# A change to a kernel

A Trainium2 kernel in raw Bass. Each change is traced through the code before it is run; then its result is given, and at the end why.

## The inputs

From the reference program:

~~~python
kernel_name = 'mk_conv_seq_d4_conv_nchw128_r2_38d5db'
~~~

The reference program's inputs, by name, type and shape:

~~~text
x: float32 [32, 64, 56, 56]
L0_conv_w1: float32 [64, 64, 3, 3]
L0_conv_gamma1: float32 [64]
L0_conv_beta1: float32 [64]
L0_conv_w2: float32 [64, 64, 3, 3]
L0_conv_gamma2: float32 [64]
L0_conv_beta2: float32 [64]
L1_conv_ln_g: float32 [64]
L1_conv_ln_b: float32 [64]
L1_conv_in_proj_w: float32 [64, 16]
L1_conv_conv_w: float32 [32, 4]
L1_conv_conv_b: float32 [32]
L1_conv_x_proj_w: float32 [33, 32]
L1_conv_dt_proj_w: float32 [32, 1]
L1_conv_dt_proj_b: float32 [32]
L1_conv_A_log: float32 [32, 16]
L1_conv_D: float32 [32]
L1_conv_out_proj_w: float32 [16, 32]
L2_conv_W1: float32 [32, 4, 64]
L2_conv_b1: float32 [32, 4]
L2_conv_W2: float32 [32, 4, 4, 3, 3]
L2_conv_b2: float32 [32, 4]
L2_conv_W3: float32 [32, 64, 4]
L2_conv_b3: float32 [32, 64]
L3_conv_k_td: float32 [9, 64, 64]
L3_conv_k_dt: float32 [9, 64, 64]
L3_conv_k_lr: float32 [9, 64, 64]
L3_conv_k_rl: float32 [9, 64, 64]
~~~

## The kernel

This version passes the check below. Parts that the changes do not touch are left out, as marked.

~~~python
from contextlib import ExitStack
import concourse.bass as bass
from concourse import mybir
ALU = mybir.AluOpType
ACT = mybir.ActivationFunctionType
F32 = mybir.dt.float32
BF16 = mybir.dt.bfloat16
F32R = mybir.dt.float32r
P = 128
C = 64
HC = 4
GR = 4
DI = 32
NS = 16
H = W = 56
HW = H * W
HALF = W // 2
PIX = H * HALF
KW = 9
# ... lines 20 to 37 stand in the diff
def columns(pack):
    at, out = 0, {}
    for name, n in pack:
        out[name] = (at, at + n)
        at += n
    return out, at
def build(nc, x, pack_a, pack_c, pack_d, pack_s, out):
    N = x.shape[0]
    PAIRS = N // 2
# ... lines 47 to 49 left out
    T = 448
    TR = T // W
    KT = HW // T
    ST = 2 * KT
    UN = 4 * GR
    GRP = N // 2
    CH = GRP // 2
    assert CH % 2 == 0
    ca, na = columns(PACK_A)
    cc, ncc = columns(PACK_C)
    cd, nd = columns(PACK_D)
# ... lines 61 to 66 stand in the diff
            return ctx.enter_context(nc.semaphore(name))
        def sb(stack, name, shape, dt=F32):
            return stack.enter_context(nc.sbuf_tensor(name, shape, dt))
        ps = ctx.enter_context(nc.psum_tensor("ps", [P, 8, 512], F32))
# ... lines 71 to 76 left out
            yin = sb(m, "yin", [P, 2, PIX])
            yout = sb(m, "yout", [P, 2, PIX])
            stats = sb(m, "stats", [P, N * QT, 6])
        with ExitStack() as m:
# ... lines 81 to 87 stand in the diff
            xsum = sb(m, "xsum", [P, T])
            xres = sb(m, "xres", [P, T])
            xcen = sb(m, "xcen", [P, T])
            xsq = sb(m, "xsq", [P, T])
# ... lines 92 to 99 left out
            dexp = sb(m, "dexp", [P, T])
            dln = sb(m, "dln", [P, T])
            dw = sb(m, "dw", [P, T])
            dq = sb(m, "dq", [P, T])
# ... lines 104 to 115 stand in the diff
            otile = sb(m, "otile", [P, 2, TR, HALF + 1])
        with ExitStack() as m:
            wd = sb(m, "wd", [P, nd])
            ws = sb(m, "ws", [P, ns])
            rmix = sb(m, "rmix", [P, 9, C + 1])
# ... lines 121 to 124 left out
            R = sb(m, "R", [P, GRP, PIX])
            pv = sb(m, "pv", [P, 2, 4, CH, HALF + 2 * PADS])
        phase_done = sem("phase_done")
        pack_in = sem("pack_in")
# ... lines 129 to 131 left out
        def conv_sems(s):
            return {n: sem(f"{s}_{n}") for n in (
                "weights_ready", "in_loaded0", "in_loaded1", "padded", "high", "split",
# ... lines 135 to 138 left out
        pads_zeroed = sem("pads_zeroed")
        S = {n: sem("c_" + n) for n in (
            "gates", "zeroed", "prep", "wdt_mm", "ready", "ln_loaded", "x_summed", "x_relu", "centred",
# ... lines 142 to 150 stand in the diff
        def vec_a(i):
            return wa[:, ca["vecs"][0] + i:ca["vecs"][0] + i + 1]
        def vec_c(i):
            return wc[:, cc["vecs"][0] + i:cc["vecs"][0] + i + 1]
        def wcs(name, i, n):
            a = cc[name][0] + i * n
            return wc[:, a:a + n]
# ... lines 158 to 160 left out
        def conv_pe(pe, s, layer):
            pe.wait_ge(s["weights_ready"], 1)
            with pe.Fori(0, PAIRS) as i:
                for b in range(2):
                    pe.wait_ge(s["split"], i * 2 + (b + 1))
                    for q in range(QT):
                        pe.wait_ge(s["psum_free"], i * 8 + b * QT + q + 1)
                        for kx in range(3):
                            for ab in range(2):
                                for part in range(2):
                                    mm = pe.matmul(ps[:, b * QT + q, 0:QN], signs[:, layer, kx * 2 + ab, :],
                                                   xparts[:, b, part, q * QR + ab:q * QR + ab + QR, kx:kx + W],
                                                   start=(kx + ab + part == 0), stop=(kx + ab + part == 4))
# ... lines 174 to 179 left out
        def split_low(v, s, n, b):
            v.wait_ge(s["high"], n + 1)
            v.tensor_tensor(xparts[:, b, 1, :, :], xpad[:, b, :, :], xparts[:, b, 0, :, :].bitcast(F32), ALU.subtract)\
                .then_inc(s["split"], 1)
        def conv_dve(v, s, ready, i, b, last=False):
            n = i * 2 + b
            for q in range(QT):
# ... lines 187 to 193 left out
                v.tensor_copy(yout[:, b, q * QN:(q + 1) * QN], ps[:, b * QT + q, 0:QN]).then_inc(s["out_ready"], 1)
                v.bn_stats(stats[:, i * 8 + (b * QT + q), :], ps[:, b * QT + q, 0:QN]).then_inc(s["psum_free"], 1)
# ... lines 196 to 203 left out
        def batch_stats(v, s, g0, scale, shift):
# ... lines 205 to 212 left out
            v.scalar_tensor_tensor(col(3), col(0), col(0), col(1), ALU.mult, ALU.add).then_inc(s["stat_mean"], 1)
            v.wait_ge(s["stat_halves"], 1)
            step(v.tensor_copy(col(4, 2), ps[:, 0, 0:2]))
            step(v.tensor_scalar(col(6), col(4), -1.0, None, ALU.mult))
            v.scalar_tensor_tensor(col(7), col(4), col(6), col(5), ALU.mult, ALU.add).then_inc(s["stat_var"], 1)
            v.wait_ge(s["stat_rstd"], 2)
            step(v.tensor_scalar(col(7), col(7), EPS, -0.5, ALU.add, ALU.mult))
            step(v.tensor_tensor(col(9), col(8), col(8), ALU.mult))
            step(v.tensor_scalar(col(9), col(9), col(7), 1.5, ALU.mult, ALU.add))
            step(v.tensor_tensor(col(8), col(8), col(9), ALU.mult))
            step(v.tensor_tensor(col(scale), vec_a(g0), col(8), ALU.mult))
            step(v.scalar_tensor_tensor(col(shift), col(scale), col(6), vec_a(g0 + 1), ALU.mult, ALU.add))
        def rstd_act(a, s):
# ... lines 226 to 228 left out
            a.activation(col(8), col(14), ACT.Exp, scale=-0.5).then_inc(s["stat_rstd"], 1)
        def halves_pe(pe, s):
            pe.wait_ge(s["stat_mean"], 1)
            pe.matmul(ps[:, 0, 0:2], wa[:, ca["halves"][0]:ca["halves"][1]], col(2, 2),
                      start=True, stop=True).then_inc(s["stat_halves"], 1)
# ... lines 234 to 240 stand in the diff
        AT = {}
        for t in range(ST):
            for name in TASKS:
                if not name.startswith("ln") or t == 0 or t >= 8:
# ... lines 245 to 251 stand in the diff
                self.tile = p * ST + t
                self.next = p * ST + (t + 1)
                self.next_u = UB[(t + 1) % ST]
                self.par = (t + 1) % 2
                ft = (t + 2) % ST
                self.far = p * ST + (t + 2)
                self.far_s, self.far_k, self.far_u = ft // KT, ft % KT, UB[ft]
                self.far_xn = (p + (t + 2) // ST) * KT + ft % KT + 1
                self.has_ln = t == 0 or t >= 8
                self.ln = p * KT + 6 if t == 0 else p * KT + (KT + t - 8)
                self.ln_k = 6 if t == 0 else t - 8
                self.ln_pair = p if t == 0 else (p + 1) % PAIRS
                self.ln_out = p * ST if t == 0 else p * ST + t
            def tmp(self, name):
                i = AT[(self.t, name)]
                return self.p * TMP + (i + BASE), (i + BASE) % 2
            def two_back(self, name):
                order = [n for n in TASKS if not n.startswith("ln") or self.has_ln]
                i = order.index(name) - 2
                if i < 0:
                    return order[i], self.next - 1 if order[i].startswith("bc") else self.far - 1
                back = order[i]
                return back, self.next if back.startswith("bc") else self.ln if back.startswith("ln") else self.far
        class Ahead:
            def __init__(self, k):
                self.k, self.ahead = k, True
                self.par, self.next, self.next_u = 0, 0, 0
# ... lines 279 to 286 left out
        def wait_bank(pe, st, name):
            back = st.two_back(name)
            if back is None:
# ... lines 290 to 296 stand in the diff
                pe.wait_ge(S["sz_ready"], n + 2)
            else:
                pe.wait_ge(S[{"u": "u_ready", "dt": "d_relu"}[back]], n + 1)
        def tmp_pe(pe, st, name, emit):
            n, bank = st.tmp(name)
            wait_bank(pe, st, name)
            emit(ps[:, TMP_BANK + bank, 0:T]).then_inc(S["tmp_done"], 1)
        def conv_tap(pe, st, k):
# ... lines 305 to 309 left out
            mm = pe.matmul(ps[:, TMP_BANK + bank, 0:T], wtap[:, st.far_s, k, :], xn[:, a:a + T],
# ... lines 311 to 313 left out
        def pe_task(pe, st, name):
            if name == "z":
                def emit(o):
                    a = st.far_k * T + 3
                    return pe.matmul(o, wcs("gate_in", st.far_s, P), xn[:, a:a + T], start=True, stop=True)
            elif name == "dt":
                pe.wait_ge(S["u_ready"], st.far + 1)
                def emit(o):
                    return pe.matmul(o, wdt[:, :], u[:, st.far_u, :], start=True, stop=True)
            elif name.startswith("bc"):
                def emit(o):
                    return pe.matmul(o, wcs("spread_bc", int(name[2:]), P), u[:, st.next_u, :], start=True, stop=True)
            elif name == "lnc":
                pe.wait_ge(S["x_relu"], st.ln + 1)
                def emit(o):
                    return pe.matmul(o, wcs("centre", 0, P), xres[:, :], start=True, stop=True)
            else:
                pe.wait_ge(S["squared"], st.ln + 1)
                def emit(o):
                    return pe.matmul(o, wcs("average", 0, P), xsq[:, :], start=True, stop=True)
            tmp_pe(pe, st, name, emit)
        def act_task(a, st, name):
            n, bank = st.tmp(name)
            src = ps[:, TMP_BANK + bank, 0:T]
            a.wait_ge(S["tmp_done"], n + 1)
            if name == "u":
                if not st.ahead:
                    a.wait_ge(S["y_gated"], st.tile + 2)
                a.activation(u[:, st.far_u, :], src, ACT.Silu, bias=vec_c(2)).then_inc(S["u_ready"], 1)
            elif name == "z":
                a.activation(sz[:, st.far_u, :], src, ACT.Silu).then_inc(S["sz_ready"], 1)
            elif name == "dt":
                if not st.ahead or st.k:
                    a.wait_ge(S["delta"], st.far)
                a.activation(dabs[:, :], src, ACT.Abs, bias=vec_c(3)).then_inc(S["d_abs"], 1)
                a.activation(drelu[:, :], src, ACT.Relu, bias=vec_c(3)).then_inc(S["d_relu"], 1)
                a.wait_ge(S["d_abs"], st.far + 1)
                a.activation(dexp[:, :], dabs[:, :], ACT.Exp, scale=-1.0).then_inc(S["d_exp"], 1)
                a.wait_ge(S["d_exp"], st.far + 1)
                a.activation(dln[:, :], dexp[:, :], ACT.Ln, bias=1.0).then_inc(S["d_ln"], 1)
                a.activation(dw[:, :], dexp[:, :], ACT.Identity, bias=1.0).then_inc(S["d_w"], 1)
                a.wait_ge(S["d_w"], st.far + 1)
                a.activation(dq[:, :], dw[:, :], ACT.Identity, bias=vec_c(4)).then_inc(S["d_q"], 1)
# ... lines 357 to 363 stand in the diff
                a.copy(xcen[:, :], src).then_inc(S["centred"], 1)
                a.activation(xsq[:, :], src, ACT.Square).then_inc(S["squared"], 1)
            else:
                a.activation(xvar[:, :], src, ACT.Ln, bias=vec_c(5)).then_inc(S["var_copied"], 1)
                a.wait_ge(S["var_copied"], st.ln + 1)
                a.activation(xrstd[:, :], xvar[:, :], ACT.Exp, scale=-0.5).then_inc(S["rstd"], 1)
        def ln_load(sp, st):
            if not (st.ahead and st.k == 0):
                sp.wait_ge(S["x_summed"], st.ln)
            a = st.ln_k * T
            for dst, src in ((lnx, x), (lny, y2)):
                v = src.rearrange("(g n) c h w -> g (n c) (h w)", n=2)
                sp.dma_start(dst[:, :], v[st.ln_pair, :, a:a + T]).then_inc(S["ln_loaded"], 16)
        def ln_sum(v, st):
            v.wait_ge(S["ln_loaded"], (st.ln + 1) * 32)
            if not (st.ahead and st.k == 0):
                v.wait_ge(S["x_relu"], st.ln)
            v.scalar_tensor_tensor(xsum[:, :], lny[:, :], col(SCALE2), lnx[:, :], ALU.mult, ALU.add)\
                .then_inc(S["x_summed"], 1)
        def ln_relu(a, st):
            a.wait_ge(S["x_summed"], st.ln + 1)
            if not (st.ahead and st.k == 0):
                a.wait_ge(S["centred"], st.ln)
            a.activation(xres[:, :], xsum[:, :], ACT.Relu, bias=col(SHIFT2)).then_inc(S["x_relu"], 1)
        def ln_scale(v, st):
            v.wait_ge(S["rstd"], st.ln + 1)
            if not (st.ahead and st.k == 0):
                v.wait_ge(S["xn_ready"], st.ln)
            v.scalar_tensor_tensor(xg[:, :], xcen[:, :], vec_c(0), xrstd[:, :], ALU.mult, ALU.mult)\
                .then_inc(S["scaled"], 1)
        def ln_shift(a, st):
            a.wait_ge(S["scaled"], st.ln + 1)
            if not st.ahead:
                a.wait_ge(S["out_mm"], st.ln_out + 2)
            k = st.ln_k * T + 3
            a.activation(xn[:, k:k + T], xg[:, :], ACT.Identity, bias=vec_c(1)).then_inc(S["xn_ready"], 1)
        def delta_log(g, st):
            if not st.ahead:
                g.wait_ge(S["delta"], st.next)
            g.wait_ge(S["d_q"], st.next + 1)
            g.tensor_tensor(ds2[:, :], dexp[:, :], dq[:, :], ALU.subtract).then_inc(S["d_s2"], 1)
            g.wait_ge(S["d_s2"], st.next + 1)
            g.tensor_tensor(ds1[:, :], dln[:, :], ds2[:, :], ALU.add).then_inc(S["d_s1"], 1)
        def delta_min(v, st):
            v.wait_ge(S["d_s1"], st.next + 1)
# ... lines 409 to 479 stand in the diff
            v.wait_ge(S["exp_done"], n + 3)
# ... lines 481 to 501 stand in the diff
                mm = pe.matmul(ps[DI * grp:DI * (grp + 1), Y_BANK, 0:T], wcs("reduce_n", b, DI),
                               prod[:, (b * GR + grp) % 8, :], start=False, stop=(b == 3))
            mm.then_inc(S["y_summed"], 1)
        def gate(v, tile, ub):
            v.wait_ge(S["y_summed"], tile * 4 + 8)
            v.wait_ge(S["out_mm"], tile + 2)
            v.wait_ge(S["sz_ready"], tile + 2)
            v.tensor_tensor(yg[:, :], ps[:, Y_BANK, 0:T], sz[:, ub, :], ALU.mult).then_inc(S["y_gated"], 1)
        def project_out(pe, tile, s, k):
            pe.wait_ge(S["y_gated"], tile + 3)
            pe.wait_ge(S["out_evac"], tile * 2 + 3)
            for odd, lo in ((1, 0), (0, C)):
                o = ps[lo:lo + C, O_BANK, 0:T // 2]
                pe.matmul(o, wcs("proj_out", 0, C), yg[:, odd:T:2], start=True, stop=False)
                mm = pe.matmul(o, wcs("residual", s, C), xn[:, 3 + k * T + odd:3 + k * T + T:2], start=False, stop=True)
            mm.then_inc(S["out_mm"], 1)
        def evacuate(a, tile, par, n_before):
            a.wait_ge(S["out_mm"], tile + 3)
            a.wait_ge(S[f"out_stored{par}"], n_before * 16 + 16)
            for half, slot in ((0, 1), (1, 0)):
                src = ps[C * half:C * half + C, O_BANK, 0:T // 2].rearrange("p (r j) -> p r j", j=HALF)
                a.copy(otile[C * half:C * half + C, par, :, slot:slot + HALF], src).then_inc(S["out_evac"], 1)
        def store(sp, tile, par, img, k):
            sp.wait_ge(S["out_evac"], tile * 2 + 5)
            sp.dma_start(x3[img, :, k * TR:(k + 1) * TR, :], otile[:, par, :, :]).then_inc(S[f"out_stored{par}"], 16)
        def ended(p, t):
            tile = p * ST + (t - 1)
            tt = (t - 1) % ST
            par = tt % 2
            before = p * KT + (t // 2 if par else (t - 1) // 2)
            img = (p * 2 + (N - 1)) % N if t == 0 else p * 2 + tt // KT
# ... lines 533 to 536 left out
        def scan_loops(e, body, columns_start=lambda: None):
            for d in range(4):
                lo, hi = steps_of(d)
# ... lines 540 to 560 left out
        def _(sp):
            sp.dma_start(wa[:, :], pack_a).then_inc(pack_in, 16)
            sp.wait_ge(pads_zeroed, 1)
            def load_x(i, b):
                im = i * 2 + b
                rows = x[im].rearrange("c (r two) w -> c r two w", two=2)
                sp.dma_start(xpad[0:C, b, 1:HALF + 1, 1:W + 1], rows[:, :, 1, :]).then_inc(sa[f"in_loaded{b}"], 16)
                sp.dma_start(xpad[C:P, b, 0:HALF, 1:W + 1], rows[:, :, 0, :]).then_inc(sa[f"in_loaded{b}"], 16)
            load_x(0, 0)
            load_x(0, 1)
            with sp.Fori(0, PAIRS - 1) as i:
                for b in range(2):
                    sp.wait_ge(sa["split"], i * 2 + (b + 1))
# ... lines 574 to 580 left out
                    sp.dma_start(yin[:, b, :], y1[i * 2 + (2 + b)]).then_inc(sbm[f"in_loaded{b}"], 16)
            barrier(sp, 2)
            sp.dma_start(wc[:, :], pack_c).then_inc(pack_in, 16)
# ... lines 584 to 598 stand in the diff
            sp.wait_ge(S["out_stored0"], (before + 1) * 16)
            barrier(sp, 3)
            sp.dma_start(wd[:, :], pack_d).then_inc(pack_in, 16)
# ... lines 602 to 608 left out
        def _(pe):
# ... lines 610 to 616 left out
            pe.matmul(ps[:, 0, 0:P], wcs("dt_rows", 0, P)[0:HC, :], wcs("dt_rows", 1, P)[0:HC, :],
                      start=True, stop=True).then_inc(S["wdt_mm"], 1)
            pe.wait_ge(S["ready"], 4)
            for k in range(6):
                st = Ahead(k)
                pe_task(pe, st, "lnc")
                pe_task(pe, st, "lnv")
# ... lines 624 to 630 stand in the diff
                conv_tap(pe, st, k)
            pe_task(pe, st, "z")
# ... lines 633 to 652 stand in the diff
                            elif name.startswith("sum"):
                                sum_states(pe, st.tile, int(name[3:]), UB[t])
                            elif name.startswith("tap"):
                                conv_tap(pe, st, int(name[3:]))
                            elif st.has_ln or not name.startswith("ln"):
                                pe_task(pe, st, name)
            tile, ub, s, k, par, before, img = ended(PAIRS, 0)
# ... lines 660 to 664 left out
            for tap in range(9):
                mm = pe.matmul(ps[:, tap // 5, (tap % 5) * (C + 1):(tap % 5 + 1) * (C + 1)],
# ... lines 667 to 671 left out
            for tap in range(9):
                for half in range(2):
                    pe.matmul(ps[C * half:C * half + C, 2 + tap // 5, (tap % 5) * C:(tap % 5 + 1) * C],
                              rmix[:, tap, 0:C], w3, start=True, stop=True)
            for half in range(2):
                o = slice(C * half, C * half + C)
                pe.matmul(ps[o, 4, 0:9], w3, rmix[:, :, C:C + 1].rearrange("p a b -> p (a b)"), start=True, stop=True)
                pe.matmul(ps[o, 5, 0:1], w3, wd[:, cd["b2"][0]:cd["b2"][1]], start=True, stop=False)
                mm = pe.matmul(ps[o, 5, 0:1], wd[:, cd["b3"][0]:cd["b3"][1]], wd[:, cd["ones"][0]:cd["ones"][1]],
# ... lines 681 to 683 left out
            with pe.Fori(0, 2) as g:
                for ch in range(2):
                    pe.wait_ge(D[f"row{ch}"], g * 220 + 1)
                pe.sem_inc(D["gates"], 1)
# ... lines 688 to 709 left out
                def columns_start():
                    for ch in range(2):
                        pe.wait_ge(D[f"copied{ch}"], g * COPIES + 85)
                    pe.sem_inc(D["gates"], 1)
                scan_loops(pe, body, columns_start)
        @block.scalar
        def _(a):
# ... lines 717 to 731 left out
            def norm(i, b, first):
                a.wait_ge(sbm[f"in_loaded{b}"], (i + 1) * 16)
                if not first:
                    a.wait_ge(sbm["split"], i * 2 + (b - 1))
                for half, slot in ((0, 1), (1, 0)):
                    o = slice(C * half, C * half + C)
                    a.activation(xpad[o, b, slot:slot + HALF, 1:W + 1],
                                 yin[o, b, :].rearrange("p (r w) -> p r w", w=W), ACT.Relu,
                                 bias=bn[o, SHIFT1:SHIFT1 + 1], scale=bn[o, SCALE1:SCALE1 + 1]).then_inc(sbm["padded"], 1)
# ... lines 741 to 760 left out
            a.activation(nega[:, :], wcs("a_log", 0, UN), ACT.Exp).then_inc(S["prep"], 1)
            a.wait_ge(S["prep"], 1)
            a.activation(nega[:, :], nega[:, :], ACT.Copy, scale=-1.0).then_inc(S["ready"], 1)
            a.wait_ge(S["ready"], 4)
            for k in range(6):
                st = Ahead(k)
                ln_relu(a, st)
                act_task(a, st, "lnc")
                act_task(a, st, "lnv")
                ln_shift(a, st)
            for k in range(2):
# ... lines 772 to 774 left out
                act_task(a, st, "z")
                a.preload_act_table_set("natural_log_exp_and_others")
                act_task(a, st, "dt")
# ... lines 778 to 785 stand in the diff
                for t in range(ST):
                    st = Step(p, t)
                    tile, ub, s, k, par, before, img = ended(p, t)
                    for j in range(UN):
                        decay(a, *unit(st, j + LEAD["decay"]))
                        for name in ACT_AT.get(j, ()):
                            if name == "silu":
# ... lines 793 to 800 stand in the diff
                                if st.has_ln:
                                    ln_relu(a, st)
                            elif name == "shift":
                                if st.has_ln:
                                    ln_shift(a, st)
                            elif st.has_ln or not name.startswith("ln"):
                                act_task(a, st, name)
            tile, ub, s, k, par, before, img = ended(PAIRS, 0)
            evacuate(a, tile, par, before)
            barrier(a, 3)
            with a.Fori(0, 2) as g:
                for ch in range(2):
                    a.wait_ge(D["evacuated"], (g + 1) * GRP * QT + 8)
                    a.copy(pv[:, ch, 0, :, PADS:PADS + HALF], R[:, ch * CH:(ch + 1) * CH, 0:HALF])\
                        .then_inc(D[f"copied{ch}"], 1)
                def body(d, m, mi, half):
                    r = position(d, m)
                    for ch in range(2):
                        im = slice(ch * CH, (ch + 1) * CH)
                        new = pv[:, ch, mi % 4, :, PADS:PADS + HALF]
                        if d == 0:
                            a.wait_ge(D[f"row{ch}"], g * 220 + m + 1)
                            a.copy(R[:, im, bass.ds(r * HALF, HALF)], new).then_inc(D[f"copied{ch}"], 1)
                        elif d == 1:
# ... lines 825 to 842 left out
                        if mi == 110:
                            a.wait_ge(D[f"copied{ch}"], g * COPIES + 56 + 28)
                            src = R[:, im, :].rearrange("p n (j w) -> p n j w", w=W)
                            a.copy(pv[:, ch, 3, :, PADS:PADS + HALF], src[:, :, :, 0]).then_inc(D[f"copied{ch}"], 1)
                scan_loops(a, body)
                for ch in range(2):
                    a.wait_ge(D[f"copied{ch}"], (g + 1) * COPIES)
                    a.sem_inc(D["gates"], 1)
                    with a.Fori(0, CH) as n:
                        for half in range(2):
                            rows = out[g * GRP + n + ch * CH].rearrange("c (r two) w -> c r two w", two=2)
                            a.dma_start(rows[:, :, 1 - half, :],
                                        R[C * half:C * half + C, n + ch * CH, :].rearrange("p (r w) -> p r w", w=W))\
# ... lines 856 to 859 left out
        def _(v):
            v.memset(xpad[:, :, :, :], 0.0).then_inc(pads_zeroed, 1)
            v.sem_inc(sa["psum_free"], 8)
            v.sem_inc(sbm["psum_free"], 8)
            for b in range(2):
                v.sem_inc(sa[f"stored{b}"], 16)
                v.sem_inc(sbm[f"stored{b}"], 16)
            v.sem_inc(sa["conv_done"], 4)
            v.sem_inc(sbm["conv_done"], 4)
# ... lines 869 to 876 left out
            v.memset(otile[:, :, :, :], 0.0)
            v.memset(hs[:, :, :], 0.0).then_inc(S["ready"], 1)
            v.wait_ge(pack_in, 32)
# ... lines 880 to 886 stand in the diff
            v.sem_inc(S["exp_done"], 2)
# ... lines 888 to 894 stand in the diff
            for k in range(6):
                st = Ahead(k)
                ln_sum(v, st)
# ... lines 898 to 905 stand in the diff
                for t in range(ST):
                    st = Step(p, t)
                    tile, ub, s, k, par, before, img = ended(p, t)
                    for j in range(UN):
                        drive(v, *unit(st, j + LEAD["drive"]))
                        scan(v, st, j)
# ... lines 912 to 919 stand in the diff
                                if st.has_ln:
                                    ln_sum(v, st)
                            elif st.has_ln:
                                ln_scale(v, st)
            tile, ub, s, k, par, before, img = ended(PAIRS, 0)
            gate(v, tile, ub)
            barrier(v, 3)
            v.memset(xpad3[:, :, :, :], 0.0).then_inc(D["zeroed"], 1)
            v.sem_inc(D["conv_done"], 8)
            v.sem_inc(D["stored0"], 16)
            v.sem_inc(D["stored1"], 16)
            v.sem_inc(D["row0"], 1)
            v.sem_inc(D["row1"], 1)
# ... lines 933 to 940 left out
            step(v.tensor_copy(rmix[:, 0:5, :], ps[:, 0, 0:5 * (C + 1)].rearrange("p (t c) -> p t c", c=C + 1)))
            step(v.tensor_copy(rmix[:, 5:9, :], ps[:, 1, 0:4 * (C + 1)].rearrange("p (t c) -> p t c", c=C + 1)))
            v.wait_ge(D["prep_mm"], 2)
            lo, hi = slice(0, C), slice(C, P)
            def tap(part, ky, kx):
                i = ky * 3 + kx
                return ps[part, 2 + i // 5, (i % 5) * C:(i % 5 + 1) * C]
# ... lines 948 to 973 left out
            v.sem_inc(D["evacuated"], 8)
            v.sem_inc(D["bias_ready"], 1)
            bm = bmap[:, :, :].rearrange("p h j -> p (h j)")
            with v.Fori(0, 2) as g:
                for ch in range(2):
                    v.wait_ge(D[f"stored{ch}"], g * CH * 32 + 16)
                    v.sem_inc(D["gates"], 1)
# ... lines 981 to 1012 left out
                def columns_start():
                    for ch in range(2):
                        v.wait_ge(D[f"copied{ch}"], g * COPIES + 85)
                    v.sem_inc(D["gates"], 1)
                scan_loops(v, body, columns_start)
        @block.gpsimd
        def _(g):
# ... lines 1020 to 1038 left out
def pack(np, parts, layout):
    cols, n = columns(layout)
    out = np.zeros((P, n), np.float32)
    for name, a in parts.items():
        lo, hi = cols[name]
        out[:a.shape[0], lo:hi] = a.reshape(a.shape[0], hi - lo)
    return out
def pair_blocks(np, w, rows):
    o = np.zeros((2, C, 3, 2, 2, C), np.float32)
# ... lines 1048 to 1050 left out
    return o.reshape(P, 6 * P)
def scan_blocks(np, k):
    o = np.zeros((2, C, KS, 2, C), np.float32)
# ... lines 1054 to 1059 left out
    return o.reshape(P, KS * P)
def lay_out(np, a):
    eye = np.eye(C, dtype=np.float32)
    two = lambda v: np.concatenate([v, v])[:, None]
    c1, c2 = a["L0_conv_w1"].transpose(2, 3, 1, 0), a["L0_conv_w2"].transpose(2, 3, 1, 0)
    pa = pack(np, {
        "conv1": pair_blocks(np, c1, 0), "conv2": pair_blocks(np, c2, 0),
        "halves": np.tile(eye / 2, (2, 2)),
        "vecs": np.concatenate([two(a[f"L0_conv_{n}"]) for n in ("gamma1", "beta1", "gamma2", "beta2")]
# ... lines 1069 to 1100 stand in the diff
    mean = block.reshape(P, P)
    res = np.zeros((2, C, 2, C), np.float32)
    for s in range(2):
        res[s, :, s] = eye
# ... lines 1105 to 1117 stand in the diff
    pd = pack(np, {
        "w1b1": np.concatenate([a["L2_conv_W1"].reshape(P, C), a["L2_conv_b1"].reshape(P, 1)], 1),
        "w2": w2.reshape(P, 9 * P), "w3": a["L2_conv_W3"].transpose(0, 2, 1).reshape(P, C),
        "ident": np.tile(eye, (2, 1)), "b3": a["L2_conv_b3"], "ones": np.ones((P, 1), np.float32),
        "b2": a["L2_conv_b2"].reshape(P, 1)}, PACK_D)
    psc = pack(np, {"scan": np.concatenate([scan_blocks(np, a[f"L3_conv_k_{n}"]) for n in ("td", "dt", "lr", "rl")], 1)},
               PACK_S)
    return {"x": np.ascontiguousarray(a["x"]), "pack_a": pa, "pack_c": pc, "pack_d": pd, "pack_s": psc}
def kernel(**inputs):
# ... lines 1127 to 1132 left out
    aps = [nc.dram_tensor(f"in_{n}", v.shape, _mybir.dt.float32, kind="ExternalInput").ap() for n, v in arrays.items()]
    out = nc.dram_tensor("out_0", arrays["x"].shape, _mybir.dt.float32, kind="ExternalOutput").ap()
# ... lines 1135 to 1137 left out
~~~

## The check

Each version is built for the chip and then run in the instruction-level simulator with its race detector on. The run must end, and the outputs must be finite and agree with the reference within bounds. A version can fail by a data race, a semaphore race, a deadlock, NaN or inf, wrong values, a read of memory that it has not written, or a refusal by the build. The simulator fills memory that was never written with NaN and refuses most reads of bytes that still belong to an earlier tile. The race detector takes semaphore waits and drains, with what follows from them, as order. Queue order serves between TensorE's matmuls and transposes, except in the row-tile case below; on another engine it does not order a compute instruction's write after an earlier compute instruction's read, whatever the distance. It also counts as data races, when nothing orders them, two engines on one PSUM bank and 32-partition quadrant, reads included; two matmuls from different row tiles of one tiling mode into one bank and quadrant; and two Pool instructions in which different Q7 cores both read or both write the same 16 partitions, the cores being counted from each operand's start partition. A wait on an engine's compute instruction covers its earlier compute instructions. Most reads of SBUF or PSUM bytes last written under another tensor's name are refused, padding included.

## Change 1, to the kernel above

~~~diff
--- before.py
+++ after.py
@@ -20,18 +20,19 @@
 KS = 5
 PADS = 2
 EPS = 1e-5
-PE_AT = {0: ["bc0", "last3"], 3: ["bc1"], 5: ["lnc"], 7: ["sum0"], 8: ["project", "lnv"], 10: ["tap0", "tap2"],
+PE_AT = {0: ["last3"], 1: ["b"], 3: ["bc1"], 5: ["project", "lnc"], 8: ["sum0", "lnv"], 10: ["tap0", "tap2"],
          12: ["tap1"], 13: ["tap3", "sum1", "z", "dt"], 14: ["sum2"]}
-ACT_AT = {1: ["bc0"], 2: ["relu"], 4: ["bc1"], 5: ["cast0"], 7: ["cast1"], 8: ["lnc"], 11: ["lnv"],
-          12: ["shift", "evacuate"], 14: ["silu", "u", "z", "exp"], 15: ["dt"]}
-DVE_AT = {0: ["add_x"], 3: ["min", "gate"], 6: ["rest0"], 8: ["rest1"], 10: ["scale"]}
+ACT_AT = {2: ["relu"], 4: ["bc1"], 6: ["evacuate"], 8: ["lnc"], 11: ["lnv"],
+          12: ["shift"], 14: ["silu", "u", "z", "exp"], 15: ["dt"]}
+DVE_AT = {0: ["add_x"], 3: ["min", "gate"], 10: ["scale"]}
 POOL_AT = {0: ["delta_log", "delta_u"]}
-LEAD = {"du": 2, "delta": 3, "decay": 2, "drive": 1}
+LEAD = {"decay": 4, "drive": 1}
+SLOTS = 8
 TASKS = [{"tap0": "u"}.get(n, n) for j in range(16) for n in PE_AT.get(j, ())
          if n[:2] in ("bc", "ln", "z", "dt") or n == "tap0"]
 PACK_A = [("conv1", 6 * P), ("conv2", 6 * P), ("halves", P), ("vecs", 5)]
 PACK_C = [("conv_in", 2 * P), ("gate_in", 2 * P), ("taps", 4 * P), ("spread_bc", 2 * P),
-          ("select_d", 4 * P), ("reduce_n", 4 * DI), ("skip", P), ("proj_out", C), ("residual", 2 * C),
+          ("reduce_n", 4 * DI), ("skip", P), ("proj_out", C), ("residual", 2 * C),
           ("centre", P), ("average", P), ("dt_rows", 2 * P), ("vecs", 6), ("a_log", 16)]
 PACK_D = [("w1b1", C + 1), ("w2", 9 * P), ("w3", C), ("ident", C), ("b3", C), ("ones", 1), ("b2", 1)]
 PACK_S = [("scan", 4 * KS * P)]
@@ -61,6 +62,7 @@
     cs, ns = columns(PACK_S)
     y1 = nc.dram_tensor("y1_pairs", (N, P, PIX), F32, kind="Internal").ap()
     y2 = nc.dram_tensor("y2_nchw", (N, C, H, W), F32, kind="Internal").ap()
+    copies = nc.dram_tensor("delta_and_du", (2, P, 2, T), F32, kind="Internal").ap()
     x3 = nc.dram_tensor("x3_column_pairs", (N, P, H, HALF + 1), F32, kind="Internal").ap()
     with ExitStack() as ctx:
         def sem(name):
@@ -81,7 +83,6 @@
             wc = sb(m, "wc", [P, ncc])
             wtap = sb(m, "wtap", [P, 2, 4, P])
             wdt = sb(m, "wdt", [P, P])
-            seld = sb(m, "seld", [P, 4, P], BF16)
             nega = sb(m, "nega", [P, UN])
             lnx = sb(m, "lnx", [P, T])
             lny = sb(m, "lny", [P, T])
@@ -104,12 +105,9 @@
             ds1 = sb(m, "ds1", [P, T])
             ds2 = sb(m, "ds2", [P, T])
             dlt = sb(m, "dlt", [P, 2, T])
-            rest = sb(m, "rest", [P, 2, T])
-            parts = sb(m, "parts", [P, 2, 3, T], BF16)
-            stack = sb(m, "stack", [96, 2, 2, GR, T], BF16)
-            bsp = sb(m, "bsp", [P, 2, 2, T])
+            spread = sb(m, "spread", [P, SLOTS, 2, T])
+            csp = sb(m, "csp", [P, 2, T])
             da = sb(m, "da", [P, 8, T])
-            dbu = sb(m, "dbu", [P, 8, T])
             hs = sb(m, "hs", [P, UN, T])
             prod = sb(m, "prod", [P, 8, T])
             yg = sb(m, "yg", [P, T])
@@ -142,9 +140,9 @@
             "squared", "var_copied", "rstd", "scaled", "xn_ready",
             "tmp_done", "u_ready", "sz_ready", "d_abs", "d_relu", "d_exp", "d_ln", "d_w", "d_q",
             "d_s1", "d_s2", "d_min", "delta", "delta_u",
-            "cast", "rest", "split", "stacked",
-            "bc_ready", "d_spread", "du_spread", "exp_done", "dbu_done", "scan_done", "prod_done",
+            "dlt_stored", "b_ready", "c_ready", "exp_done", "dbu_done", "scan_done", "prod_done",
             "y_summed", "y_gated", "out_mm", "out_evac", "out_stored0", "out_stored1")}
+        spread_in = [sem(f"c_spread_in{i}") for i in range(SLOTS)]
         D = {n: sem("d_" + n) for n in (
             "loaded0", "loaded1", "zeroed", "gates", "prep_mm", "prep_v", "bias_ready", "conv_done", "evacuated",
             "mm0", "mm1", "row0", "row1", "copied0", "copied1", "stored0", "stored1")}
@@ -234,7 +232,7 @@
         sa["store_steps"], sbm["store_steps"] = 16, 32
         UB = [0, 1, 2, 0, 1, 2, 0, 1, 2, 3, 0, 1, 2, 3]
         assert len(UB) == ST
-        BC = ["bc0", "bc1"]
+        BC = ["bc1"]
         AHEAD = [(n, k) for k in range(6) for n in ("lnc", "lnv")] + [(n, 0) for n in ["u", "z", "dt"] + BC] + \
             [(n, 1) for n in ("u", "z", "dt")]
         BASE = len(AHEAD)
@@ -245,7 +243,14 @@
                     AT[(t, name)] = len(AT)
         TMP = len(AT)
         assert TMP % 2 == 0
-        D_BANK, DU_BANK, TMP_BANK, Y_BANK, O_BANK = 0, 2, 4, 6, 7
+        DBU_BANK, B_BANK, TMP_BANK, Y_BANK, O_BANK = 0, 3, 5, 7, 7
+        ROUND = ST * UN
+        def dbu_bank(st, j):
+            return DBU_BANK + (st.t * UN + j) % 3
+        def dbu_bank_back(st, j):
+            i = st.t * UN + j
+            back = [m for m in range(i - 5, i) if (m % ROUND) % 3 == i % 3]
+            return i - back[-1]
         class Step:
             def __init__(self, p, t):
                 self.p, self.t, self.ahead = p, t, False
@@ -290,7 +295,7 @@
                 return
             back, n = back
             if back.startswith("bc"):
-                pe.wait_ge(S["bc_ready"], n * 2 + int(back[2:]) + 1)
+                pe.wait_ge(S["c_ready"], n + 1)
             elif back.startswith("ln"):
                 pe.wait_ge(S["squared" if back == "lnc" else "var_copied"], n + 1)
             elif back == "z":
@@ -357,7 +362,7 @@
             elif name.startswith("bc"):
                 if not st.ahead:
                     a.wait_ge(S["prod_done"], st.tile * UN + UN)
-                a.copy(bsp[:, st.par, int(name[2:]), :], src).then_inc(S["bc_ready"], 1)
+                a.copy(csp[:, st.par, :], src).then_inc(S["c_ready"], 1)
             elif name == "lnc":
                 if not (st.ahead and st.k == 0):
                     a.wait_ge(S["scaled"], st.ln)
@@ -409,71 +414,47 @@
             v.tensor_tensor(ds1[:, :], ds1[:, :], dexp[:, :], ALU.min).then_inc(S["d_min"], 1)
         def delta_times_u(g, st):
             if not st.ahead:
-                g.wait_ge(S["split"], st.next)
+                g.wait_ge(S["dlt_stored"], st.next * 16)
                 g.wait_ge(S["delta_u"], st.next)
             g.wait_ge(S["d_min"], st.next + 1)
             g.tensor_tensor(dlt[:, 0, :], ds1[:, :], drelu[:, :], ALU.add).then_inc(S["delta"], 1)
             g.wait_ge(S["delta"], st.next + 1)
             g.wait_ge(S["u_ready"], st.next + 1)
             g.tensor_tensor(dlt[:, 1, :], dlt[:, 0, :], u[:, st.next_u, :], ALU.mult).then_inc(S["delta_u"], 1)
-        def cast_part(a, st, part):
-            if part == 0:
-                a.wait_ge(S["delta_u"], st.next + 1)
-                if not st.ahead:
-                    a.wait_ge(S["stacked"], st.next * 192)
-                src = dlt[:, :, :]
-            else:
-                a.wait_ge(S["rest"], st.next + 1)
-                src = rest[:, :, :]
-            a.copy(parts[:, :, part, :], src).then_inc(S["cast"], 1)
-        def rest_of(v, st, part):
-            v.wait_ge(S["cast"], st.next * 2 + part + 1)
-            if part == 0:
-                v.tensor_tensor(rest[:, :, :], dlt[:, :, :], parts[:, :, 0, :], ALU.subtract).then_inc(S["rest"], 1)
-            else:
-                v.tensor_tensor(parts[:, :, 2, :], rest[:, :, :], parts[:, :, 1, :], ALU.subtract)\
-                    .then_inc(S["split"], 1)
-        def stack_parts(sp, st):
+        def b_states(pe, st):
+            pe.wait_ge(S["u_ready"], st.next + 1)
             if not st.ahead:
-                sp.wait_ge(S["du_spread"], (st.next - 1) * UN + 1)
-                sp.sem_inc(S["gates"], 1)
-            for part in range(3):
-                if part < 2:
-                    sp.wait_ge(S["cast"], st.next * 2 + (part + 1))
-                else:
-                    sp.wait_ge(S["split"], st.next + 1)
-                for grp in range(GR):
-                    sp.dma_start(stack[DI * part:DI * (part + 1), st.par, :, grp, :],
-                                 parts[DI * grp:DI * (grp + 1), :, part, :]).then_inc(S["stacked"], 16)
+                pe.wait_ge(S["dbu_done"], st.tile * UN + 2)
+            pe.matmul(ps[:, B_BANK + st.par, 0:T], wcs("spread_bc", 0, P), u[:, st.next_u, :], start=True, stop=True)\
+                .then_inc(S["b_ready"], 1)
+        def store_delta(sp, st):
+            sp.wait_ge(S["delta_u"], st.next + 1)
+            sp.dma_start(copies[st.par], dlt[:, :, :]).then_inc(S["dlt_stored"], 16)
+            sp.wait_ge(S["dlt_stored"], st.next * 16 + 16)
+            sp.sem_inc(S["gates"], 1)
+        def load_spread(sp, tile, par, j):
+            b, grp = j // GR, j % GR
+            n = tile * UN + j
+            sp.wait_ge(S["scan_done"], n + 1)
+            lo = DI * grp + 8 * b
+            src = copies[par, lo:lo + 8].rearrange("r a t -> r (a t)").partition_broadcast(NS)
+            sp.dma_start(spread[:, j % SLOTS, :, :], src).then_inc(spread_in[j % SLOTS], 16)
         def unit(st, j):
             return (st, j) if j < UN else (Step(st.p, st.t + 1) if st.t + 1 < ST else Step(st.p + 1, 0), j - UN)
-        def spread_delta(pe, st, j):
-            b, grp = j // GR, j % GR
-            if j == 0:
-                pe.wait_ge(S["stacked"], (st.tile + 1) * 192)
-            pe.wait_ge(S["exp_done"], st.tile * UN + j + 1)
-            pe.matmul(ps[:, D_BANK + j % 2, 0:T], seld[0:96, b, :], stack[:, st.t % 2, 0, grp, :],
-                      start=True, stop=True).then_inc(S["d_spread"], 1)
-        def spread_du(pe, st, j):
-            b, grp = j // GR, j % GR
-            if j == 0:
-                pe.wait_ge(S["stacked"], (st.tile + 1) * 192)
-            pe.wait_ge(S["dbu_done"], st.tile * UN + j + 1)
-            pe.matmul(ps[:, DU_BANK + j % 2, 0:T], seld[0:96, b, :], stack[:, st.t % 2, 1, grp, :],
-                      start=True, stop=True).then_inc(S["du_spread"], 1)
+        def wait_spread(e, st, j):
+            e.wait_ge(spread_in[j % SLOTS], st.tile * (UN // SLOTS * 16) + (j // SLOTS + 1) * 16)
         def decay(a, st, j):
             n = st.tile * UN + j
-            a.wait_ge(S["d_spread"], n + 2)
+            wait_spread(a, st, j)
             a.wait_ge(S["scan_done"], n + 1)
-            a.activation(da[:, j % 8, :], ps[:, D_BANK + j % 2, 0:T], ACT.Exp, scale=nega[:, j:j + 1])\
+            a.activation(da[:, j % 8, :], spread[:, j % SLOTS, 0, :], ACT.Exp, scale=nega[:, j:j + 1])\
                 .then_inc(S["exp_done"], 1)
         def drive(v, st, j):
-            n = st.tile * UN + j
-            v.wait_ge(S["du_spread"], n + 2)
+            wait_spread(v, st, j)
             if j == 0:
-                v.wait_ge(S["bc_ready"], st.tile * 2 + 1)
-            v.wait_ge(S["scan_done"], n + 1)
-            v.tensor_tensor(dbu[:, j % 8, :], ps[:, DU_BANK + j % 2, 0:T], bsp[:, st.t % 2, 0, :],
+                v.wait_ge(S["b_ready"], st.tile + 1)
+            v.wait_ge(S["scan_done"], st.tile * UN + (j + 9 - dbu_bank_back(st, j)))
+            v.tensor_tensor(ps[:, dbu_bank(st, j), 0:T], spread[:, j % SLOTS, 1, :], ps[:, B_BANK + st.t % 2, 0:T],
                             ALU.mult).then_inc(S["dbu_done"], 1)
         def scan(v, st, j):
             n = st.tile * UN + j
@@ -481,21 +462,22 @@
             v.wait_ge(S["dbu_done"], n + 3)
             v.wait_ge(S["prod_done"], n + 1)
             first = st.t % KT == 0
-            v.tensor_tensor_scan(hs[:, j, :], da[:, j % 8, :], dbu[:, j % 8, :],
+            v.tensor_tensor_scan(hs[:, j, :], da[:, j % 8, :], ps[:, dbu_bank(st, j), 0:T],
                                  0.0 if first else hs[:, j, T - 1:T], ALU.mult, ALU.add)\
                 .then_inc(S["scan_done"], 1)
         def times_c(g, st, j):
             n = st.tile * UN + j
             g.wait_ge(S["scan_done"], n + 9)
             if j == 0:
-                g.wait_ge(S["bc_ready"], st.tile * 2 + 2)
+                g.wait_ge(S["c_ready"], st.tile + 1)
             if j % GR == 0:
                 g.wait_ge(S["y_summed"], st.tile * 4 + j // GR + 3)
-            g.tensor_tensor(prod[:, j % 8, :], hs[:, j, :], bsp[:, st.t % 2, 1, :], ALU.mult)\
+            g.tensor_tensor(prod[:, j % 8, :], hs[:, j, :], csp[:, st.t % 2, :], ALU.mult)\
                 .then_inc(S["prod_done"], 1)
         def sum_states(pe, tile, b, ub=None):
             if b == 0:
                 pe.wait_ge(S["y_gated"], tile + 2)
+                pe.wait_ge(S["out_evac"], tile * 2 + 3)
                 pe.matmul(ps[:, Y_BANK, 0:T], wcs("skip", 0, P), u[:, ub, :], start=True, stop=False)
             for grp in range(GR):
                 pe.wait_ge(S["prod_done"], tile * UN + b * GR + grp + 17)
@@ -584,15 +566,22 @@
             for k in range(6):
                 ln_load(sp, Ahead(k))
             st = Ahead(0)
-            stack_parts(sp, st)
+            store_delta(sp, st)
+            for j in range(SLOTS):
+                load_spread(sp, 0, 0, j)
             with sp.Fori(0, PAIRS) as p:
                 for t in range(ST):
                     st = Step(p, t)
                     tile, ub, s, k, par, before, img = ended(p, t)
                     if st.has_ln:
                         ln_load(sp, st)
-                    stack_parts(sp, st)
-                    store(sp, tile, par, img, k)
+                    for j in range(SLOTS, UN):
+                        load_spread(sp, st.tile, t % 2, j)
+                        if j == 13:
+                            store(sp, tile, par, img, k)
+                    store_delta(sp, st)
+                    for j in range(SLOTS):
+                        load_spread(sp, st.next, st.par, j)
             tile, ub, s, k, par, before, img = ended(PAIRS, 0)
             store(sp, tile, par, N - 1, k)
             sp.wait_ge(S["out_stored1"], (before + 2) * 16)
@@ -624,7 +613,10 @@
             st = Ahead(0)
             for k in range(4):
                 conv_tap(pe, st, k)
-            for name in ["z", "dt"] + BC:
+            for name in ["z", "dt"]:
+                pe_task(pe, st, name)
+            b_states(pe, st)
+            for name in BC:
                 pe_task(pe, st, name)
             st = Ahead(1)
             for k in range(4):
@@ -633,20 +625,15 @@
             pe_task(pe, st, "dt")
             for b in range(3):
                 sum_states(pe, -1, b, UB[-1])
-            for j in range(max(LEAD["delta"], LEAD["du"])):
-                if j < LEAD["du"]:
-                    spread_du(pe, Step(0, 0), j)
-                if j < LEAD["delta"]:
-                    spread_delta(pe, Step(0, 0), j)
             with pe.Fori(0, PAIRS) as p:
                 for t in range(ST):
                     st = Step(p, t)
                     tile, ub, s, k, par, before, img = ended(p, t)
                     for j in range(UN):
-                        spread_du(pe, *unit(st, j + LEAD["du"]))
-                        spread_delta(pe, *unit(st, j + LEAD["delta"]))
                         for name in PE_AT.get(j, ()):
-                            if name == "project":
+                            if name == "b":
+                                b_states(pe, st)
+                            elif name == "project":
                                 project_out(pe, tile, s, k)
                             elif name == "last3":
                                 sum_states(pe, tile, 3)
@@ -778,8 +765,6 @@
                 if k == 0:
                     for name in BC:
                         act_task(a, st, name)
-                    for part in range(2):
-                        cast_part(a, st, part)
             for j in range(LEAD["decay"]):
                 decay(a, Step(0, 0), j)
             with a.Fori(0, PAIRS) as p:
@@ -793,8 +778,6 @@
                                 a.preload_act_table_set("silu_and_others")
                             elif name == "exp":
                                 a.preload_act_table_set("natural_log_exp_and_others")
-                            elif name.startswith("cast"):
-                                cast_part(a, st, int(name[4]))
                             elif name == "evacuate":
                                 evacuate(a, tile, par, before)
                             elif name == "relu":
@@ -880,7 +863,6 @@
             for s in range(2):
                 for k in range(4):
                     ins = v.tensor_tensor(wtap[:, s, k, :], wcs("conv_in", s, P), wcs("taps", k, P), ALU.mult)
-            v.tensor_copy(seld[:, :, :], wc[:, cc["select_d"][0]:cc["select_d"][1]].rearrange("p (b m) -> p b m", m=P))
             v.wait_ge(S["wdt_mm"], 1)
             v.tensor_copy(wdt[:, :], ps[:, 0, 0:P]).then_inc(S["ready"], 1)
             v.wait_ge(S["ready"], 4)
@@ -888,7 +870,7 @@
             v.sem_inc(S["dbu_done"], 2)
             v.sem_inc(S["scan_done"], 8)
             v.sem_inc(S["prod_done"], 16)
-            for name in ("d_spread", "du_spread", "y_gated", "out_mm", "sz_ready", "out_evac"):
+            for name in ("y_gated", "out_mm", "sz_ready", "out_evac"):
                 v.sem_inc(S[name], 1)
             for par in range(2):
                 v.sem_inc(S[f"out_stored{par}"], 16)
@@ -898,8 +880,6 @@
                 ln_scale(v, st)
             st = Ahead(0)
             delta_min(v, st)
-            for part in range(2):
-                rest_of(v, st, part)
             for j in range(LEAD["drive"]):
                 drive(v, Step(0, 0), j)
             with v.Fori(0, PAIRS) as p:
@@ -912,8 +892,6 @@
                         for name in DVE_AT.get(j, ()):
                             if name == "min":
                                 delta_min(v, st)
-                            elif name.startswith("rest"):
-                                rest_of(v, st, int(name[4]))
                             elif name == "gate":
                                 gate(v, tile, ub)
                             elif name == "add_x":
@@ -1069,32 +1047,30 @@
                                + [np.full((P, 1), EPS, np.float32)], 1)}, PACK_A)
     ip = a["L1_conv_in_proj_w"]
     cm = C // HC
-    n8 = DI // GR
-    by_group = lambda v: v.reshape((GR, n8) + v.shape[1:])
-    conv_in, gate_in = (np.zeros((2, HC, cm, 2, GR, HC, n8), np.float32) for _ in range(2))
-    out_w = np.zeros((GR, HC, n8, HC, cm), np.float32)
-    bc = np.zeros((GR, HC, n8, 2, HC, 2, NS), np.float32)
-    dtr = np.zeros((HC, 2, GR, HC, n8), np.float32)
+    by_group = lambda v: v.reshape((GR, 4, 2) + v.shape[1:])
+    conv_in, gate_in = (np.zeros((2, HC, cm, 2, GR, 4, HC, 2), np.float32) for _ in range(2))
+    out_w = np.zeros((GR, 4, HC, 2, HC, cm), np.float32)
+    bc = np.zeros((GR, 4, HC, 2, 2, NS, HC, 2), np.float32)
+    dtr = np.zeros((HC, 2, GR, 4, HC, 2), np.float32)
     xp = a["L1_conv_x_proj_w"]
     for c in range(HC):
         for s in range(2):
-            conv_in[s, c, :, s, :, c, :] = by_group(ip[:DI]).transpose(2, 0, 1)
-            gate_in[s, c, :, s, :, c, :] = by_group(ip[DI:]).transpose(2, 0, 1)
-        out_w[:, c, :, c, :] = by_group(np.ascontiguousarray(a["L1_conv_out_proj_w"].T))
+            conv_in[s, c, :, s, :, :, c] = by_group(ip[:DI]).transpose(3, 0, 1, 2)
+            gate_in[s, c, :, s, :, :, c] = by_group(ip[DI:]).transpose(3, 0, 1, 2)
+        out_w[:, :, c, :, c, :] = by_group(np.ascontiguousarray(a["L1_conv_out_proj_w"].T))
         for i in range(2):
-            bc[:, c, :, i, c] = by_group(np.ascontiguousarray(xp[1 + NS * i:1 + NS * (i + 1)].T))[:, :, None, :]
-        dtr[c, 0, :, c] = by_group(xp[0])
-        dtr[c, 1, :, c] = by_group(a["L1_conv_dt_proj_w"][:, 0])
-    place = lambda v: np.broadcast_to(by_group(v)[:, None], (GR, HC, n8) + v.shape[1:]).reshape((P,) + v.shape[1:])
+            bc[:, :, c, :, i, :, c] = by_group(np.ascontiguousarray(xp[1 + NS * i:1 + NS * (i + 1)].T))[..., None]
+        dtr[c, 0, :, :, c] = by_group(xp[0])
+        dtr[c, 1, :, :, c] = by_group(a["L1_conv_dt_proj_w"][:, 0])
+    place = lambda v: np.broadcast_to(by_group(v)[:, :, None], (GR, 4, HC, 2) + v.shape[1:]).reshape((P,) + v.shape[1:])
     four = lambda v: place(v)[:, None]
-    sel_d = np.zeros((3, HC, n8, 4, HC, 2, NS), np.float32)
-    red = np.zeros((HC, 2, NS, 4, HC, n8), np.float32)
+    red = np.zeros((NS, HC, 2, 4, 4, HC, 2), np.float32)
     for b in range(4):
         for c in range(HC):
             for k in range(2):
-                sel_d[:, c, 2 * b + k, b, c, k, :] = 1
-                red[c, k, :, b, c, 2 * b + k] = 1
-    al = a["L1_conv_A_log"].reshape(GR, 4, 2, NS).transpose(2, 3, 1, 0).reshape(2 * NS, 16)
+                red[:, c, k, b, b, c, k] = 1
+    al = a["L1_conv_A_log"].reshape(GR, 4, 2, NS).transpose(3, 2, 1, 0)
+    al = np.broadcast_to(al[:, None], (NS, HC, 2, 4, GR)).reshape(P, 16)
     block = np.zeros((2, C, 2, C), np.float32)
     for s in range(2):
         block[s, :, s] = 1 / C
@@ -1105,13 +1081,13 @@
     pc = pack(np, {
         "conv_in": conv_in.reshape(P, 2 * P), "gate_in": gate_in.reshape(P, 2 * P),
         "taps": np.broadcast_to(place(a["L1_conv_conv_w"]).T.reshape(1, 4 * P), (P, 4 * P)),
-        "skip": np.diag(place(a["L1_conv_D"])), "spread_bc": bc.reshape(P, 2 * P), "select_d": sel_d.reshape(96, 4 * P), "reduce_n": red.reshape(P, 4 * DI),
+        "skip": np.diag(place(a["L1_conv_D"])), "spread_bc": bc.reshape(P, 2 * P), "reduce_n": red.reshape(P, 4 * DI),
         "proj_out": out_w.reshape(P, C), "residual": res.reshape(P, 2 * C),
         "centre": np.eye(P, dtype=np.float32) - mean, "average": mean, "dt_rows": dtr.reshape(HC, 2 * P),
         "vecs": np.concatenate([two(a["L1_conv_ln_g"]), two(a["L1_conv_ln_b"]), four(a["L1_conv_conv_b"]),
                                 four(a["L1_conv_dt_proj_b"]), np.full((P, 1), -1, np.float32),
                                 np.full((P, 1), EPS, np.float32)], 1),
-        "a_log": np.tile(al, (HC, 1))}, PACK_C)
+        "a_log": al}, PACK_C)
     w2 = np.zeros((32, 4, 9, 32, 4), np.float32)
     for g in range(32):
         w2[g, :, :, g, :] = a["L2_conv_W2"][g].transpose(1, 2, 3, 0).reshape(4, 9, 4)
~~~

### Trace

1. Hunks in order.
- Tables: PE, ACT and DVE positions; `LEAD` is decay 4, drive 1; `SLOTS = 8`; `select_d` leaves `PACK_C`.
- DRAM `copies` (2, P, 2, T) is new. `seld`, `rest`, `parts`, `stack`, `bsp`, `dbu` go; `spread` (8 slots) and `csp` come.
- Semaphores: seven go; `dlt_stored`, `b_ready`, `c_ready` and eight `spread_in` come.
- `BC = ["bc1"]`. Banks: dbu 0-2, B 3-4, TMP 5-6, Y and O both 7.
- `wait_bank` and the bc copy use `c_ready`. `delta_times_u` waits on `dlt_stored`.
- New `b_states`, `store_delta`, `load_spread`, `wait_spread`; changed `decay`, `drive`, `scan`, `times_c`, `sum_states`.
- SP, PE, ACT and DVE programs, initial increments, host layout.

2. Space. Per partition, removed: 3584 + 5376 + 14336 + 7168 + 14336 + 1024, plus 2048 of `select_d`, is 47872 bytes. Added: 28672 + 3584 = 32256. SBUF use falls.

3. TMP banks. TASKS is bc1, lnc, lnv, u, z, dt. Four tasks times 14 steps plus two times 7 gives TMP = 70, even. BASE = 19. Does the odd BASE break alternation? Ahead z1 is number 17 (bank 1) and step 0 bc1 is number 19 (bank 1), which waits `sz_ready` at far-1+2 = 3, met by z1. lnv looks back to bc1 with `c_ready` at next+1, u to lnc, and dt to u. These match. The ahead `two_back` is left out.

4. dbu banks. Unit i uses i % 3 and the round is 224, with 224 % 3 = 2. For i=0 the last user of bank 0 is 222 (distance 2); for i=1 it is 223 (distance 2); for i=2 it is 221 (distance 5); after that the distance is 3. `scan_done` starts at 8, so scan m gives m+9 and the wait `j + 9 - back` is exactly the last user's scan. The shortest distance, 2, needs only scan n-1 before drive n+1, already issued. At i=0 of tile 0 the wait is 7, below 8. The scan waits `dbu_done` n+3, its own drive.

5. Operands. `drive` takes one SBUF and one PSUM input and writes fp32 PSUM. The scan takes `da` from SBUF and dbu from PSUM. The Trainium skill's PSUM page allows at most one PSUM tensor input on VectorE; both comply. Banks 0-2 are touched by DVE alone inside the loop.

6. B bank. `b_states` for next writes bank 3+(t+1)%2, last read by drives of tile-1. `dbu_done >= tile*16+2` with start 2 means exactly those drives. `drive` at j=0 waits `b_ready` tile+1. This closes.

7. Shared bank 7. `y_gated` starts at 1 and gate(tile) brings tile+3, which `project_out` awaits before overwriting Y. Evacuation brings `out_evac` to tile*2+5. `sum_states(st.tile, 0)` waits st.tile*2+3, which is the evacuation of st.tile-1. No project stands between sum0 (j=8) and last3 (next j=0). Gate reads after `y_summed`. No collision, and each group is consumed before the next start flag.

8. Slots. Load n waits scan n-8, which has waited for decay n-8 and drive n-8, the only readers of that slot. The `spread_in` target for tile 1, j=9 is 32+32 = 64, the fourth load of slot 1. Each slot has its own semaphore and one load in flight.

9. DRAM `copies`. `store_delta` waits for its full 16 before the loads. At step t it rewrites the parity of tile t-1; SP has by then waited for scan(tile, 7), which follows every drive of tile t-1 and so every load. Pool rewrites `dlt` only after `dlt_stored >= next*16`, the store of next-1. This closes.

10. Deadlock. ACT j=12 decays next unit 0, needing load next 0, needing scan 8 and `delta_u`. Pool's delta work needs `min` at DVE j=3. DVE j=10 `scale` needs ACT j=11, whose decay 15 needs load 15, which needs scan 7. SP's store before it needs evacuation at ACT j=6, which needs project at PE j=5 and gate at DVE j=3. PE sum0 needs that evacuation and prods 0-3. PE z stands behind sum1, which needs prods 4-7; DVE has passed scan 7. SP's load next 7 needs scan 15, and ln_load follows it; DVE reaches scan 15 first, and `add_x` comes one step later. No cycle in the printed lines; part of Pool's program is left out.

11. Layout. A channel sits at grp*32 + b*8 + c*2 + k, so lo = 32*grp + 8*b is right. The broadcast source is [16, 8, 896], giving partition n*8 + c*2 + k. `bc`, `red` and `al` all use n outermost, then c, k. `nega` column b*4+grp equals j. Values agree. The source has 128 rows of 896 against a destination of [128, 2, 448]: equal element order and count; whether the builder takes unequal dimension lists is not printed.

12. The end of the loop. At the last trip SP still runs `store_delta` and `for j in range(SLOTS): load_spread(sp, st.next, st.par, j)`, eight DMAs for a tile past the last. Who waits for them? `decay` with lead 4 runs units 0-3 of that tile and waits `spread_in[0..3]`; `drive` runs unit 0. Units 4-7 have no reader and no waiter. SP then stores, waits `out_stored1` and `out_stored0`, and calls `barrier(sp, 3)`.

13. Do the store waits cover those loads? They name other DMAs' semaphores. The Trainium skill's DMA page says completion is not FIFO per issuing engine, and a later k = 1 DMA's full count says nothing about an earlier k = 16 DMA's other 15 engines. The removed scheme had no such tail: `spread_du` at j=0 of the extra tile waited `stacked` for (tile+1)*192, all its DMAs.

14. What follows in those bytes? The `ExitStack` of this phase closes, and `wd`, `ws`, `rmix`, `R`, `pv` and others are allocated over the same region. Slots 4-7 span 14336 bytes per partition. `R` alone is GRP * 6272 bytes, with GRP at least 4 from the CH assertion, so overlap with `spread` is probable, though omitted allocations prevent an exact address. A write there after the barrier is unordered with the late loads. `barrier` itself is left out, so whether it drains outstanding DMAs cannot be read.

15. Weighing. In-loop accesses close: the riskiest, bank 7 shared by Y and O, closes on `pe.wait_ge(S["out_evac"], tile * 2 + 3)`. What stays open is the four tail loads into `spread` slots 4-7, which no printed wait reaches before the memory is reused. The forecast is a data race between one of those DMA writes and the next phase's use of the bytes, tempered by the unseen barrier and addresses.

Verdict before the run: it fails with a data race (chance of passing: 40 in 100).

### Result

The version passed the check. It also gave the right result on a Trainium2 chip.

## Why change 1 passed

A near version failed with a data race:

~~~text
RaceCondition: Single-core race (core 0)
WRITE(ps) without proper synchronization with prior op READ(ps) which is DVE instruction #694, but this WRITE is only synchronized with DVE instructions through #692.
Prior Instruction I-7395 : DVE TensorScalarPtr wait:S[c_prod_done]>=R[DVE_tmp_7392] out=[dt.float32@hs_set:[[7168, 128], [1, 448]]] in=[dt.float32@da_set:[[3584, 128], [1, 448]], 0, dt.float32@ps_set:[[4096, 128], [1, 448]]] op0=AluOpType.mult reverse0=False op1=AluOpType.add reverse1=False apply_transpose=False is_tensor_scalar_addr=False is_scalar_tensor_tensor=True is_tensor_tensor_scan=True negate_second_output=False  update:S[c_scan_done]++1
[cut]
~~~

From that version to this one:

~~~diff
--- before.py
+++ after.py
@@ -244,5 +244,12 @@
         TMP = len(AT)
         assert TMP % 2 == 0
-        DBU_BANK, B_BANK, TMP_BANK, Y_BANK, O_BANK = 0, 2, 4, 6, 6
+        DBU_BANK, B_BANK, TMP_BANK, Y_BANK, O_BANK = 0, 3, 5, 7, 7
+        ROUND = ST * UN
+        def dbu_bank(st, j):
+            return DBU_BANK + (st.t * UN + j) % 3
+        def dbu_bank_back(st, j):
+            i = st.t * UN + j
+            back = [m for m in range(i - 5, i) if (m % ROUND) % 3 == i % 3]
+            return i - back[-1]
         class Step:
             def __init__(self, p, t):
@@ -447,5 +454,6 @@
             if j == 0:
                 v.wait_ge(S["b_ready"], st.tile + 1)
-            v.tensor_tensor(ps[:, DBU_BANK + j % 2, 0:T], spread[:, j % SLOTS, 1, :], ps[:, B_BANK + st.t % 2, 0:T],
+            v.wait_ge(S["scan_done"], st.tile * UN + (j + 9 - dbu_bank_back(st, j)))
+            v.tensor_tensor(ps[:, dbu_bank(st, j), 0:T], spread[:, j % SLOTS, 1, :], ps[:, B_BANK + st.t % 2, 0:T],
                             ALU.mult).then_inc(S["dbu_done"], 1)
         def scan(v, st, j):
@@ -455,5 +463,5 @@
             v.wait_ge(S["prod_done"], n + 1)
             first = st.t % KT == 0
-            v.tensor_tensor_scan(hs[:, j, :], da[:, j % 8, :], ps[:, DBU_BANK + j % 2, 0:T],
+            v.tensor_tensor_scan(hs[:, j, :], da[:, j % 8, :], ps[:, dbu_bank(st, j), 0:T],
                                  0.0 if first else hs[:, j, T - 1:T], ALU.mult, ALU.add)\
                 .then_inc(S["scan_done"], 1)
~~~

The easiest place to break was a PSUM bank reused between two VectorE instructions. `drive` leads `scan` by one unit, so the order is drive n+1, then scan n. In the near version, `DBU_BANK + j % 2` sent drive n+1 into the bank scan n-1 had just read, and the printed `drive` lines in its diff have no `scan_done` wait.

The message names `tensor_tensor_scan`, DVE #694, as the reader and says the write is synchronized only through #692. The writer is not named; likely it is that `drive`. The check's text gives the rule: queue order on VectorE does not order a write after an earlier read.

The passing version adds `v.wait_ge(S["scan_done"], st.tile * UN + (j + 9 - dbu_bank_back(st, j)))`. The start value is 8, so scan m brings m+9, and the wait is exactly the bank's last reader. Three banks normally put that reader 3 units back. At the wrap 224 % 3 = 2, and `dbu_bank_back` gives 2, 2, 5 for units 0, 1, 2. At tile 0 the targets are 7, 8 and 6, all met by the initial 8. A distance of 2 needs only a scan already issued, so nothing deadlocks.

The move to three banks pushes Y and O to bank 7, kept apart by `pe.wait_ge(S["out_evac"], tile * 2 + 3)`.

The trace in hindsight. Steps 14 and 15 went wrong. Step 12 correctly saw that `load_spread(sp, st.next, st.par, j)` at the last trip fills slots 4-7 with no printed reader, and step 13 correctly saw that the store waits name other DMAs' semaphores. Step 14 then assumed that nothing before the reuse covers those DMAs and took it as probable that `R` lies over those slots, while itself stating that neither the barrier nor the addresses could be read. Step 15 turned those two assumptions into the verdict.

Between the loads and the next phase the printed lines show a store, two `out_stored` waits that do not name those loads, and `barrier(sp, 3)`, whose body is left out. They establish neither a missing wait nor an overlap, so the suspicion had no demonstrated conflicting pair and should have stayed open with little weight. The passing version does have these tail loads; the run reports no race on them, though it does not say whether a wait or the placement protects them.

Step 4 was right and held the real risk, but checked tile 0 only at unit 0; unit 1 has the tight target, 8. Step 15 named bank 7 as riskiest rather than this wait. The recounts in steps 2, 3, 7 and 8 hold.

To carry over. When a VectorE instruction starts writing a rotated PSUM bank that an earlier VectorE instruction reads, check for a semaphore wait that covers that last reader, or an explicit drain between the two, including at the wrap where the unit count is not a multiple of the bank count. A conflict that needs both an unseen overlap and an unseen missing wait should not outweigh accesses that close.
